# A change to a kernel

A Trainium2 kernel in Tile. Each change is traced through the code before it is run; then its result is given, and at the end why.

## The inputs

From the reference program:

~~~python
kernel_name = 'mk_conv_preact_d4_conv_nhwc128_35ac63'
~~~

The reference program's inputs, by name, type and shape:

~~~text
x: float32 [4, 56, 56, 128]
L0_conv_wq: float32 [128, 128]
L0_conv_bq: float32 [128]
L0_conv_wk: float32 [128, 128]
L0_conv_bk: float32 [128]
L0_conv_wv: float32 [128, 128]
L0_conv_bv: float32 [128]
L0_conv_wo: float32 [128, 128]
L0_conv_bo: float32 [128]
L0_conv_w1: float32 [128, 512]
L0_conv_b1: float32 [512]
L0_conv_w2: float32 [512, 128]
L0_conv_b2: float32 [128]
L0_conv_g1: float32 [128]
L0_conv_be1: float32 [128]
L0_conv_g2: float32 [128]
L0_conv_be2: float32 [128]
L1_conv_We: float32 [128, 256]
L1_conv_be: float32 [128]
L1_conv_Wn: float32 [128, 256]
L1_conv_bn: float32 [128]
L2_conv_wK: float32 [2, 1, 32, 16, 16, 2]
L2_conv_wKs: float32 [32, 1]
L2_conv_bKs: float32 [32]
L2_conv_wQ: float32 [2, 1, 32, 16, 16, 2]
L2_conv_wQs: float32 [32, 1]
L2_conv_bQs: float32 [32]
L2_conv_wV: float32 [2, 1, 32, 16, 16, 2]
L2_conv_wVs: float32 [32, 1]
L2_conv_bVs: float32 [32]
L2_conv_wP: float32 [2, 32, 1, 32, 32, 2]
L2_conv_wPs: float32 [1, 32]
L2_conv_bPs: float32 [1]
L2_conv_wM0: float32 [2, 1, 1, 32, 32, 2]
L2_conv_wM0s: float32 [1, 1]
L2_conv_bM0s: float32 [1]
L2_conv_wM1: float32 [2, 1, 1, 32, 32, 2]
L2_conv_wM1s: float32 [1, 1]
L2_conv_bM1s: float32 [1]
L2_conv_norm_g: float32 [6]
L2_conv_norm_b: float32 [6]
L3_conv_W: float32 [128, 128, 3, 1]
L3_conv_b: float32 [128]
~~~

## The kernel

This version passes the check below. Parts that the changes do not touch are left out, as marked.

~~~python
import math
from contextlib import ExitStack
import numpy as np
import concourse.bacc as bacc
import concourse.bass as bass
import concourse.tile as tile
from concourse import mybir
from concourse.bass_utils import run_bass_kernel_spmd
F32 = mybir.dt.float32
AF = mybir.ActivationFunctionType
ALU = mybir.AluOpType
AX = mybir.AxisListType
PSUM = bass.MemoryType.PSUM
DRAM = bass.MemoryType.DRAM
P = 128
B = 4
HH = 56
TOK = HH * HH
NB = 448
NBLK = TOK // NB
WIN = 49
NPAIR = TOK // (2 * WIN)
KC = 112
NKC = TOK // KC
HEADS = 32
def bc(ap, axis, n):
    ap = ap.unsqueeze(axis)
    shape = list(ap.shape)
    shape[axis] = n
    return ap.to_broadcast(shape)
def blk(j):
    return slice(j * NB, (j + 1) * NB)
class Env:
    pass
def host_constants():
    f = np.float32
    c = {}
    c["ident"] = np.eye(P, dtype=f)
# ... lines 39 to 50 left out
def make_consts(k, pool):
    nc = k.nc
    k.nident = pool.tile([P, P], F32, name="c_nident")
    nc.vector.tensor_scalar_mul(k.nident, k.ident, -1.0)
    k.ones = pool.tile([P, P], F32, name="c_ones")
    nc.vector.memset(k.ones, 1.0)
# ... lines 57 to 62 left out
def l0_host(i):
    f = np.float32
    w = {n: i["L0_conv_" + n] for n in ("wq", "wk", "wv", "wo", "w1")}
    for n in ("bq", "bk", "bv", "bo", "b2", "g1", "be1", "g2", "be2"):
# ... lines 67 to 69 left out
    for n in "qk":
        wt = np.zeros((P, 2, P), f)
        bt = np.zeros((P, 2), f)
        for p in range(2):
            for j in range(2):
                h = 2 * p + j
                wt[:, p, 64 * j:64 * j + 32] = i["L0_conv_w" + n][:, 32 * h:32 * h + 32]
# ... lines 77 to 80 left out
        w["w" + n + "2"] = wt
        w["b" + n + "2"] = bt
    return {"w0_" + n: v for n, v in w.items()}
def load_weights(k, pool, I, prefix, w=None, only=None, but=()):
    w = w or Env()
    for n, ap in I.items():
# ... lines 87 to 91 left out
def window_order(x):
    x = np.roll(x, (-3, -3), (1, 2)).reshape(B, 8, 7, 8, 7, P)
    return x.transpose(0, 5, 1, 3, 2, 4).reshape(B, P, TOK)
def group_norm_stats(k, pool, psum, xt, tag):
    nc = k.nc
    st = pool.tile([P, NBLK, 6], F32, tag=tag + "st", name="gn_st")
    for j in range(NBLK):
        nc.vector.bn_stats(st[:, j, :], xt[:, blk(j)])
    mv = pool.tile([P, 2], F32, tag=tag + "mv", name="gn_mv")
    nc.vector.bn_aggr(mv, st.rearrange("p a b -> p (a b)"))
    ps = psum.tile([P, 512], F32, tag="mm", name="gn_ps")
    nc.tensor.matmul(ps[:, 0:1], k.g4, mv[:, 0:1], start=True, stop=True)
    mr = pool.tile([P, 2], F32, tag=tag + "mr", name="gn_mr")
    nc.vector.tensor_copy(mr[:, 0:1], ps[:, 0:1])
    t = pool.tile([P, 1], F32, tag=tag + "t", name="gn_t")
    nc.vector.tensor_sub(t, mv[:, 0:1], mr[:, 0:1])
    nc.vector.tensor_mul(t, t, t)
    nc.vector.tensor_add(t, t, mv[:, 1:2])
    ps2 = psum.tile([P, 512], F32, tag="mm", name="gn_ps2")
    nc.tensor.matmul(ps2[:, 0:1], k.g4, t, start=True, stop=True)
    nc.scalar.activation(t, ps2[:, 0:1], AF.Sqrt, bias=k.eps)
    nc.vector.reciprocal(mr[:, 1:2], t)
    return mr
def apply_norm(k, out, xt, mr):
    k.nc.vector.tensor_scalar(out, xt, mr[:, 0:1], mr[:, 1:2], ALU.subtract, ALU.mult)
def layer_norm(k, pool, psum, src, dst, g, be):
    nc = k.nc
    for j0 in range(0, NBLK, 4):
        js = list(range(j0, min(j0 + 4, NBLK)))
        n = 32 * len(js)
        pv = psum.tile([P, 512], F32, tag="acc", name="ln_pv")
        for q, j in enumerate(js):
            pm = psum.tile([P, 512], F32, tag="mm", name="ln_pm")
            nc.tensor.matmul(pm[:, :NB], k.ones_c, src[:, blk(j)], start=True, stop=True)
            nc.vector.tensor_sub(dst[:, blk(j)], src[:, blk(j)], pm[:, :NB])
            sq = pool.tile([P, NB], F32, tag="sq", name="ln_sq", bufs=2)
            nc.scalar.activation(sq, dst[:, blk(j)], AF.Square)
            nc.tensor.matmul(pv[32 * q:32 * q + 32, :NB], k.ones_c[:, 0:32], sq, start=True, stop=True)
        r = pool.tile([P, NB], F32, tag="rs", name="ln_r", bufs=2)
        nc.scalar.activation(r[:n], pv[:n, :NB], AF.Sqrt, bias=k.eps[:n])
        nc.vector.reciprocal(r[:n], r[:n])
        for q, j in enumerate(js):
            pb = psum.tile([P, 512], F32, tag="mm", name="ln_pb")
            nc.tensor.matmul(pb[:, :NB], k.ones[32 * q:32 * q + 1, :], r[32 * q:32 * q + 1, :], start=True, stop=True)
            nc.vector.scalar_tensor_tensor(dst[:, blk(j)], dst[:, blk(j)], g, pb[:, :NB], ALU.mult, ALU.mult)
            nc.scalar.activation(dst[:, blk(j)], dst[:, blk(j)], AF.Identity, bias=be)
def evac(k, i, out, ps, bias):
    if i % 2:
        k.nc.scalar.activation(out, ps, AF.Identity, bias=bias)
    else:
        k.nc.vector.tensor_scalar_add(out, ps, bias)
def copy(k, i, out, ps):
    if i % 2:
        k.nc.scalar.copy(out, ps)
    else:
        k.nc.vector.tensor_copy(out, ps)
def window_attention(k, w, xw, xf):
    nc, tc = k.nc, k.tc
    scale = 1.0 / math.sqrt(32.0)
    with ExitStack() as es:
        big = es.enter_context(tc.tile_pool(name="w_big", bufs=1))
        wk = es.enter_context(tc.tile_pool(name="w_wk", bufs=2))
        ps_s = es.enter_context(tc.tile_pool(name="w_ps_s", bufs=1, space=PSUM))
        psum = es.enter_context(tc.tile_pool(name="w_ps", bufs=2, space=PSUM))
        mr = group_norm_stats(k, wk, psum, xw, "g")
        xg = big.tile([P, TOK], F32, name="w_xg")
        apply_norm(k, xg, xw, mr)
        qT = big.tile([P, TOK], F32, name="w_qT")
        kT = big.tile([P, TOK], F32, name="w_kT")
        for j in range(NBLK):
            for i, (dst, wt, bias) in enumerate(((qT, w.wq, w.bq), (kT, w.wk, w.bk))):
                pm = psum.tile([P, 512], F32, tag="mm", name="w_pm")
                nc.tensor.matmul(pm[:, :NB], wt, xg[:, blk(j)], start=True, stop=True)
                evac(k, i, dst[:, blk(j)], pm[:, :NB], bias)
        T2 = 2 * WIN
        v = big.tile([T2, NPAIR, P], F32, name="w_v")
        for p0 in range(0, NPAIR, 4):
            pm = psum.tile([P, 512], F32, tag="mm", name="w_pv")
            for i in range(4):
                nc.tensor.matmul(pm[:T2, i * P:(i + 1) * P], xg[:, (p0 + i) * T2:(p0 + i + 1) * T2], w.wv,
                                 start=True, stop=True)
            copy(k, p0 // 4, v[:, p0:p0 + 4, :].rearrange("p a c -> p (a c)"), pm[:T2, :])
        oT = big.tile([P, TOK], F32, name="w_oT")
        for p0 in range(0, NPAIR, 4):
            t0 = p0 * T2
            ss = ps_s.tile([T2, 4, 512], F32, name="w_ss")
            for i in range(4):
                ts = slice(t0 + i * T2, t0 + (i + 1) * T2)
                for h in range(4):
                    hs = slice(32 * h, 32 * h + 32)
                    nc.tensor.matmul(ss[:, h, i * T2:(i + 1) * T2], qT[hs, ts], kT[hs, ts], start=True, stop=True)
            sm = wk.tile([T2, 4, 4, T2], F32, name="w_sm")
            mask = bc(bc(k.wmask, 1, 4), 1, 4)
            nc.vector.tensor_add(sm, ss[:, :, :4 * T2].rearrange("p h (i t) -> p h i t", i=4), mask)
            smf = sm.rearrange("p h i t -> p (h i) t")
            red = wk.tile([T2, 16], F32, tag="red", name="w_max")
            nc.vector.tensor_reduce(red, smf, AX.X, ALU.max)
            nc.gpsimd.tensor_sub(smf, smf, bc(red, 2, T2))
            nc.scalar.activation(smf, smf, AF.Exp, scale=scale)
            den = wk.tile([T2, 16], F32, tag="den", name="w_den")
            nc.vector.tensor_reduce(den, smf, AX.X, ALU.add)
            nc.vector.reciprocal(den, den)
            nc.gpsimd.tensor_mul(smf, smf, bc(den, 2, T2))
            po = psum.tile([P, 512], F32, tag="mm", name="w_po")
            for i in range(4):
                pt = psum.tile([P, 4, P], F32, tag="acc", name="w_pt")
                for h in range(4):
                    nc.tensor.transpose(pt[:T2, h, :T2], sm[:, h, i, :], k.ident[:T2, :T2])
                pT = wk.tile([T2, 4, T2], F32, name="w_pT")
                copy(k, i, pT, pt[:T2, :, :T2])
                for h in range(4):
                    hs = slice(32 * h, 32 * h + 32)
                    nc.tensor.matmul(po[hs, i * T2:(i + 1) * T2], v[:, p0 + i, hs], pT[:, h, :], start=True, stop=True)
            evac(k, p0 // 4, oT[:, t0:t0 + 4 * T2], po[:, :4 * T2], w.bv)
        for j in range(NBLK):
# ... lines 207 to 212 stand in the diff
    with ExitStack() as es:
        big = es.enter_context(tc.tile_pool(name="a_big", bufs=1))
        wk = es.enter_context(tc.tile_pool(name="a_wk", bufs=3))
        psum = es.enter_context(tc.tile_pool(name="a_ps", bufs=2, space=PSUM))
        h1 = big.tile([P, TOK], F32, tag="h1", name="a_h1")
        layer_norm(k, wk, psum, xf, h1, w.g1, w.be1)
        qa = big.tile([P, 2, 2, TOK], F32, name="a_qa")
        ka = big.tile([P, 2, TOK], F32, name="a_ka")
        for i in range(2):
            nc.gpsimd.memset(qa[64 - 64 * i:128 - 64 * i, :, i, :], 0.0)
        for j in range(NBLK):
            for p in range(2):
                pm = psum.tile([P, 512], F32, tag="mm", name="a_pk")
                nc.tensor.matmul(pm[:, :NB], w.wk2[:, p, :], h1[:, blk(j)], start=True, stop=True)
                evac(k, 1, ka[:, p, blk(j)], pm[:, :NB], w.bk2[:, p:p + 1])
                pm = psum.tile([P, 512], F32, tag="mm", name="a_pq")
                nc.tensor.matmul(pm[:, :NB], w.wq2[:, p, :], h1[:, blk(j)], start=True, stop=True)
                for i in range(2):
                    o = slice(64 * i, 64 * i + 64)
                    evac(k, i, qa[o, p, i, blk(j)], pm[o, :NB], w.bq2[o, p:p + 1])
        va = big.tile([KC, NKC, 4, 64], F32, name="a_va")
        nc.gpsimd.memset(va[:, :, :, 32:64], 1.0)
        for c0 in range(0, NKC, 4):
            pm = psum.tile([P, 512], F32, tag="mm", name="a_pv")
            for i in range(4):
                nc.tensor.matmul(pm[:KC, i * P:(i + 1) * P], h1[:, (c0 + i) * KC:(c0 + i + 1) * KC], w.wv,
                                 start=True, stop=True)
            copy(k, c0 // 4, va[:, c0:c0 + 4, :, 0:32], pm[:KC, :].rearrange("p (i h d) -> p i h d", i=4, h=4))
        oT = big.tile([P, TOK], F32, tag="h1", name="a_oT")
        mx7 = big.tile([KC, NKC, 2, NBLK], F32, name="a_mx7")
        for p in range(2):
            rows = slice(0, 97)
            for c in range(NKC):
                cs = slice(c * KC, (c + 1) * KC)
                for j in range(NBLK):
                    for i in range(2):
                        pm = psum.tile([P, 512], F32, tag="mm", name="a_p1")
                        nc.tensor.matmul(pm[:KC, :NB], qa[rows, p, i, cs], ka[rows, p, blk(j)], start=True, stop=True)
                        nc.vector.tensor_reduce(mx7[:, c, i, j:j + 1], pm[:KC, :NB], AX.X, ALU.max)
            mx = wk.tile([KC, NKC, 2], F32, name="a_mx")
            nc.vector.tensor_reduce(mx, mx7, AX.X, ALU.max)
            for j in range(NBLK):
                for i in range(2):
                    r = 64 * i + 32
                    pm = psum.tile([P, 512], F32, tag="mm", name="a_pr")
# ... lines 258 to 260 left out
                    copy(k, i, qa[r:r + 1, p, i, blk(j)], pm[r:r + 1, :NB])
            for j in range(NBLK):
                po = psum.tile([P, 512], F32, tag="acc", name="a_po")
                for c in range(NKC):
                    cs = slice(c * KC, (c + 1) * KC)
                    ss = psum.tile([KC, 2, 512], F32, tag="ss", name="a_ss")
                    for i in range(2):
                        nc.tensor.matmul(ss[:, i, :NB], ka[rows, p, cs], qa[rows, p, i, blk(j)], start=True, stop=True)
                    pT = wk.tile([KC, 2, NB], F32, name="a_pT")
                    nc.scalar.activation(pT, ss[:, :, :NB], AF.Exp, scale=scale)
                    for i in range(2):
                        nc.tensor.matmul(po[64 * i:64 * i + 64, :NB], va[:, c, 2 * p + i, :], pT[:, i, :],
                                         start=(c == 0), stop=(c == NKC - 1))
                rec = wk.tile([P, NB], F32, tag="rec", name="a_rec", bufs=2)
                for i in range(2):
                    d = slice(64 * i + 32, 64 * i + 64)
                    nc.vector.reciprocal(rec[d], po[d, :NB])
                    o = slice(64 * p + 32 * i, 64 * p + 32 * i + 32)
                    nc.vector.tensor_mul(oT[o, blk(j)], po[64 * i:64 * i + 32, :NB], rec[d])
                    nc.scalar.activation(oT[o, blk(j)], oT[o, blk(j)], AF.Identity, bias=w.bv[o])
        for j in range(NBLK):
            pm = psum.tile([P, 512], F32, tag="mm", name="a_pf")
            nc.tensor.matmul(pm[:, :NB], w.wo, oT[:, blk(j)], start=True, stop=True)
            nc.vector.scalar_tensor_tensor(xf[:, blk(j)], pm[:, :NB], w.bo, xf[:, blk(j)], ALU.add, ALU.add)
RING = 28
def fast_attention(k, w, xf):
    nc, tc = k.nc, k.tc
    scale = 1.0 / math.sqrt(32.0)
    heads = [slice(32 * h, 32 * h + 32) for h in range(4)]
    half = (slice(0, 64), slice(64, 128))
    with ExitStack() as es:
        big = es.enter_context(tc.tile_pool(name="f_big", bufs=1))
        qT = big.tile([P, TOK], F32, name="f_qT")
        kT = big.tile([P, TOK], F32, name="f_kT")
        va = big.tile([P, 25, P], F32, name="f_va")
        ring = big.tile([P, RING, NB], F32, name="f_ring")
        h1 = ring[:, 0:NBLK, :].rearrange("p a n -> p (a n)")
        with tc.tile_pool(name="f_ln", bufs=2) as lk, tc.tile_pool(name="f_ps0", bufs=2, space=PSUM) as psum:
            layer_norm(k, lk, psum, xf, h1, w.g1, w.be1)
            for j in range(NBLK):
                for i, (dst, wt, bias) in enumerate(((qT, w.wq, w.bq), (kT, w.wk, w.bk))):
                    pm = psum.tile([P, 512], F32, tag="mm", name="f_pq")
                    nc.tensor.matmul(pm[:, :NB], wt, h1[:, blk(j)], start=True, stop=True)
                    evac(k, i, dst[:, blk(j)], pm[:, :NB], bias)
            for c0 in range(0, 25, 4):
                pm = psum.tile([P, 512], F32, tag="mm", name="f_pv")
                n = min(4, 25 - c0)
                for i in range(n):
                    c = c0 + i
                    for o in half if c == 24 else (slice(0, P),):
                        nc.tensor.matmul(pm[o, i * P:(i + 1) * P], h1[:, c * P:min(c * P + P, TOK)], w.wv,
                                         start=True, stop=True)
                copy(k, c0 // 4, va[:, c0:c0 + n, :].rearrange("p a c -> p (a c)"), pm[:, :n * P])
        wk = es.enter_context(tc.tile_pool(name="f_wk", bufs=2))
        ps = es.enter_context(tc.tile_pool(name="f_ps", bufs=1, space=PSUM))
        oT = big.tile([P, TOK], F32, name="f_oT")
# ... lines 317 to 323 left out
        def sums(j, c, acc):
            e, a = (nc.gpsimd, "p") if c % 3 == 0 else (nc.vector, "d")
            before = acc.get(a)
            if before is None:
                acc[a] = slots(j, c)
                return
            acc[a] = acc.setdefault(a + "sum", wk.tile([P, 4, NB], F32, tag="acc" + a, name="f_acc" + a)
                                    if a + "sum" not in acc else None)
            e.tensor_add(acc[a], before, slots(j, c))
        def values(j, c, po, p24):
            for h in range(4):
                o = half[h % 2] if c == 24 else slice(0, P)
                p = p24[o, h // 2, :] if c == 24 else slots(j, c)[:, h, :]
                nc.tensor.matmul(po[heads[h], :NB], va[o, c, heads[h]], p, start=(c == 0), stop=(c == 24))
        def finish(j, raw, acc, p24, pd):
            for a in "dp":
                for h in range(4):
                    nc.tensor.matmul(pd[heads[h], 0, :NB], k.ones[:, 0:32], acc[a][:, h, :], start=(a == "d"), stop=False)
            for h in range(4):
                o = half[h % 2]
                nc.tensor.matmul(pd[heads[h], 0, :NB], k.ones[o, 0:32], p24[o, h // 2, :], start=False, stop=True)
            den = wk.tile([P, NB], F32, name="f_den")
            nc.vector.tensor_copy(den, pd[:, 0, :NB])
            nc.vector.reciprocal(den, den)
            nc.vector.tensor_mul(oT[:, blk(j)], raw, den)
# ... lines 349 to 356 left out
        with tc.manual_schedule(engines={mybir.EngineType.PE}):
            for j in range(NBLK):
                po = ps.tile([P, 512], F32, tag="po", name="f_po")
                raw = wk.tile([P, NB], F32, name="f_raw")
                acc, t, done = {}, 0, 0
                while t < 96:
                    turn, slot = n % 2, (96 * j + t) % RING
                    m = min((4, 3)[turn], RING - slot, 96 - t)
                    ss = bank(turn)
                    for i in range(m):
                        c, h = divmod(t + i, 4)
                        nc.tensor.matmul(ss[:, i, :NB], kT[heads[h], c * P:(c + 1) * P], qT[heads[h], blk(j)],
                                         start=True, stop=True)
                    nc.scalar.activation(ring[:, slot:slot + m, :], ss[:, :m, :NB], AF.Exp, scale=scale)
                    t += m
                    while 4 * (done + 1) <= t:
                        sums(j, done, acc)
                        late.append((n + 2, values, j, done, po, None))
                        done += 1
                    n += 1
                    flush()
                ss = bank(n % 2)
                for h in range(4):
                    nc.tensor.matmul(ss[half[h % 2], h // 2, :NB], kT[heads[h], 24 * P:TOK], qT[heads[h], blk(j)],
                                     start=True, stop=True)
                p24 = wk.tile([P, 2, NB], F32, name="f_p24")
                nc.scalar.activation(p24, ss[:, 0:2, :NB], AF.Exp, scale=scale)
                late.append((n + 2, values, j, 24, po, p24))
                late.append((n + 2, nc.vector.tensor_copy, raw, po[:, :NB]))
                late.append((n + 5, finish, j, raw, acc, p24))
                n += 1
                flush()
            flush(True)
        for j in range(NBLK):
            pm = ps.tile([P, 512], F32, tag="po", name="f_pf")
            nc.tensor.matmul(pm[:, :NB], w.wo, oT[:, blk(j)], start=True, stop=True)
            nc.vector.scalar_tensor_tensor(xf[:, blk(j)], pm[:, :NB], w.bvo, xf[:, blk(j)], ALU.add, ALU.add)
def attention_bias(k, w, pool):
    with k.tc.tile_pool(name="b_ps", bufs=1, space=PSUM) as psum:
        w.bvo = pool.tile([P, 1], F32, name="w_bvo")
# ... lines 397 to 428 stand in the diff
    N = 8 * WIN
    with ExitStack() as es:
        big = es.enter_context(tc.tile_pool(name="m_big", bufs=1))
        wk = es.enter_context(tc.tile_pool(name="m_wk", bufs=2))
        psum = es.enter_context(tc.tile_pool(name="m_ps", bufs=2, space=PSUM))
        y = big.tile([P, TOK], F32, name="m_y")
        layer_norm(k, wk, psum, xf, y, w.g2, w.be2)
        for wi in range(8):
            ts = slice(wi * N, (wi + 1) * N)
            hT = wk.tile([P, 4, N], F32, name="m_hT")
            for f in range(4):
                ph = psum.tile([P, 512], F32, tag="mm", name="m_ph")
                nc.tensor.matmul(ph[:, :N], w.w1[:, f * P:(f + 1) * P], y[:, ts], start=True, stop=True)
                nc.scalar.activation(hT[:, f, :], ph[:, :N], AF.Gelu, bias=w.b1[:, f:f + 1])
            po = psum.tile([P, 512], F32, tag="acc", name="m_po")
            for f in range(4):
                nc.tensor.matmul(po[:, :N], w.w2[:, f, :], hT[:, f, :], start=(f == 0), stop=(f == 3))
            nc.vector.scalar_tensor_tensor(xf[:, ts], po[:, :N], w.b2, xf[:, ts], ALU.add, ALU.add)
            a = xf[:, ts].rearrange("p (w i j) -> p w i j", w=8, i=7)
            x = xw[:, ts].rearrange("p (w i j) -> p w i j", w=8, i=7)
            for i0, i1 in (((0, 7),) if wi < 7 else ((0, 4), (4, 7))):
                r0 = (7 * wi + 3 + i0) % HH
                rows = x1[:, r0:r0 + i1 - i0, :]
                nc.gpsimd.tensor_add(
                    rows[:, :, 3:52].rearrange("p i (w j) -> p w i j", w=7), a[:, 0:7, i0:i1, :], x[:, 0:7, i0:i1, :])
                nc.gpsimd.tensor_add(rows[:, :, 52:56], a[:, 7, i0:i1, 0:4], x[:, 7, i0:i1, 0:4])
                nc.gpsimd.tensor_add(rows[:, :, 0:3], a[:, 7, i0:i1, 4:7], x[:, 7, i0:i1, 4:7])
EDGE_TURNS = "ddpddpdpddpddp"
def edge_layer(k, w, x1):
    nc, tc = k.nc, k.tc
    xf = x1.rearrange("p l n -> p (l n)")
    nd = 4 * EDGE_TURNS.count("d")
    quarters = [slice(32 * q, 32 * q + 32) for q in range(4)]
    with ExitStack() as es:
        big = es.enter_context(tc.tile_pool(name="e_big", bufs=1))
        wk = es.enter_context(tc.tile_pool(name="e_wk", bufs=2))
        psum = es.enter_context(tc.tile_pool(name="e_ps", bufs=2, space=PSUM))
        mr = group_norm_stats(k, wk, psum, xf, "g")
        xg = big.tile([P, TOK], F32, name="e_xg")
        apply_norm(k, xg, xf, mr)
        for j in range(NBLK):
            pa = psum.tile([P, 512], F32, tag="pa", name="e_pa")
            nc.tensor.matmul(pa[:, :NB], w.W1, xg[:, blk(j)], start=True, stop=True)
            a = wk.tile([P, NB], F32, name="e_a")
            nc.scalar.copy(a, pa[:, :NB])
            pc = psum.tile([P, 512], F32, tag="mm", name="e_pc")
            nc.tensor.matmul(pc[:, :NB], w.W2, xg[:, blk(j)], start=True, stop=True)
            c = wk.tile([P, 8, HH], F32, name="e_c")
            nc.vector.tensor_scalar(c.rearrange("p l m -> p (l m)"), pc[:, :NB], w.be, -1.0, ALU.add, ALU.mult)
            rest = wk.tile([P, 8], F32, name="e_rest")
            nc.vector.tensor_reduce(rest, c[:, :, 0:nd], AX.X, ALU.add)
            nc.vector.tensor_scalar_mul(rest, rest, -1.0)
            acc = psum.tile([P, 4, 512], F32, name="e_acc", bufs=1)
            at = {"d": 0, "p": nd}
            for g, e in enumerate(EDGE_TURNS):
                t = wk.tile([P, 4, 8, HH], F32, tag="e_" + e, name="e_t" + e, bufs=4 if e == "d" else 3)
                cm = bc(c[:, :, at[e]:at[e] + 4].rearrange("p l m -> p m l"), 3, HH)
                at[e] += 4
                if e == "d":
                    am = bc(pa[:, :NB].rearrange("p (l n) -> p l n", l=8), 1, 4)
                    nc.vector.tensor_tensor(t, am, cm, ALU.max)
                else:
                    nc.gpsimd.tensor_sub(t, bc(a.rearrange("p (l n) -> p l n", l=8), 1, 4), cm)
                    tf = t.rearrange("p m l n -> p (m l n)")
                    nc.scalar.activation(tf, tf, AF.Relu)
                for q in range(4):
                    for r, o in enumerate(quarters):
                        nc.tensor.matmul(acc[quarters[q], r, :NB], k.ident[o, o],
# ... lines 497 to 499 left out
            nc.scalar.copy(sums, acc[:, :, :NB])
            po = psum.tile([P, 512], F32, tag="mm", name="e_po")
            nc.tensor.matmul(po[:, :NB], w.Wn[:, 0, :], xg[:, blk(j)], start=True, stop=False)
            nc.tensor.matmul(po[:, :NB].rearrange("p (l n) -> p l n", l=8), w.Wn[:, 1, :], bc(rest, 2, HH),
                             start=False, stop=False)
            for r in range(4):
                nc.tensor.matmul(po[:, :NB], w.Wnq[:, r, :], sums[:, r, :], start=False, stop=(r == 3))
            o = wk.tile([P, NB], F32, name="e_o")
            nc.scalar.activation(o, po[:, :NB], AF.Relu, bias=w.bn)
            nc.vector.tensor_add(xf[:, blk(j)], xf[:, blk(j)], o)
# ... lines 510 to 524 left out
def l2_constants():
# ... lines 526 to 530 left out
    def fh(freqs, scale):
# ... lines 532 to 535 left out
        return np.stack([np.stack(x, 1), np.stack(ix, 1)], 1) * scale
    def pad(m):
        return np.concatenate([m, np.zeros(m.shape[:-1] + (64 - m.shape[-1],))], -1)
    s = math.sqrt(ND) / NPIX
# ... lines 540 to 545 left out
    c["fs"] = np.stack([pad(fh(RS, s)), pad(fh(RS, s * math.sqrt(2)))], 1)
    fr = [pad(fh(RR, v))[:, 0] for v in (s * math.sqrt(2), s)]
# ... lines 548 to 556 left out
    for ri in range(2):
        for n, r in enumerate(RS):
# ... lines 559 to 563 left out
    for ri in range(2):
        for n, r in enumerate((12, 13, 40, 41)):
# ... lines 566 to 570 left out
def l2_host(i):
# ... lines 572 to 579 left out
    for x, n in enumerate("QK"):
        v = g["w" + n][:, 0]
        v = np.concatenate([v[0][:, :12], v[1]], 1).transpose(1, 3, 2, 0)
        for j, r in enumerate(RS):
# ... lines 584 to 598 left out
    for x, rows in enumerate((at, other)):
# ... lines 600 to 631 left out
    for n in ("M0", "M1"):
        m = rows(g["w" + n][:, :, 0])[0].transpose(0, 2, 1).copy()
# ... lines 634 to 638 left out
def image_norm(k, pool, psum, src, dst, gain, keep=None):
    nc = k.nc
    s = pool.tile([P, HH], F32, tag="in_s", name="in_s")
    nc.vector.tensor_reduce(s, src, AX.X, ALU.add)
    pm = psum.tile([P, 512], F32, tag="mm", name="in_pm")
    nc.tensor.matmul(pm[:, :HH], k.ones_px, s, start=True, stop=True)
    nc.vector.tensor_sub(dst, src, bc(pm[:, :HH], 2, HH))
    sq = pool.tile([P, HH, HH], F32, tag="in_sq", name="in_sq", bufs=1)
# ... lines 647 to 649 left out
    pv = psum.tile([P, 512], F32, tag="mm", name="in_pv")
# ... lines 651 to 664 left out
        ps = psum.tile([P, 512], F32, tag="mm", name="rd_ps")
# ... lines 666 to 672 left out
def spectra(k, w, st, x2d, xad):
# ... lines 674 to 676 left out
    with ExitStack() as es:
        big = es.enter_context(tc.tile_pool(name="s_big", bufs=1))
        wk = es.enter_context(tc.tile_pool(name="s_wk", bufs=2))
        psum = es.enter_context(tc.tile_pool(name="s_ps", bufs=3, space=PSUM))
        for b in range(B):
            x2 = wk.tile([P, HH, HH], F32, name="s_x2")
            nc.sync.dma_start(x2, x2d[b])
            mr = group_norm_stats(k, wk, psum, x2.rearrange("p t h -> p (t h)"), "g")
# ... lines 685 to 696 left out
                    ps = psum.tile([P, 512], F32, tag="acc", name="s_ps")
# ... lines 698 to 708 left out
                ps = psum.tile([P, 512], F32, tag="acc", name="s_px")
# ... lines 710 to 718 left out
        wk = es.enter_context(tc.tile_pool(name="d_wk", bufs=1))
# ... lines 720 to 762 left out
def attention_weights(k, I, w, st):
    nc, tc = k.nc, k.tc
    with ExitStack() as es:
        big = es.enter_context(tc.tile_pool(name="q_big", bufs=1))
        wk = es.enter_context(tc.tile_pool(name="q_wk", bufs=2))
# ... lines 768 to 785 left out
        with tc.tile_pool(name="q_ps0", bufs=2, space=PSUM) as psum:
# ... lines 787 to 795 left out
        with tc.tile_pool(name="q_ps", bufs=1, space=PSUM) as psum:
            for bp in range(2):
# ... lines 798 to 801 left out
                acc = psum.tile([P, 4, 512], F32, name="q_acc")
                def add(u, x, rows, b2, start=False, stop=False):
# ... lines 804 to 838 left out
        with tc.tile_pool(name="q_ps1", bufs=2, space=PSUM) as psum:
            at = st.AT.rearrange("p (i f) b t -> p b i f t", f=2)
            for b in range(B):
                for i0 in range(0, 8, 4):
                    pt = psum.tile([P, 4, P], F32, name="q_pt")
# ... lines 844 to 859 left out
def attend(k, st, dd):
    nc, tc = k.nc, k.tc
    with ExitStack() as es:
        dk = es.enter_context(tc.tile_pool(name="u_dk", bufs=3))
        wk = es.enter_context(tc.tile_pool(name="u_wk", bufs=2))
        psum = es.enter_context(tc.tile_pool(name="u_ps", bufs=2, space=PSUM))
        for g in range(4):
            cs = slice(8 * g, 8 * g + 8)
            for n in (1, 2, 0):
# ... lines 869 to 875 left out
                for bp in range(2):
# ... lines 877 to 885 left out
                    po = psum.tile([P, 512], F32, tag="acc", name="u_po")
# ... lines 887 to 910 left out
def attended_rows(k, st, yd):
    nc, tc = k.nc, k.tc
    with tc.tile_pool(name="r_wk", bufs=2) as wk, tc.tile_pool(name="r_ps", bufs=4, space=PSUM) as psum:
        for bp in range(2):
            yr = wk.tile([112, 2, 32, HH], F32, name="r_y")
            for c0 in range(0, 32, 4):
                pt = psum.tile([P, 4, P], F32, name="r_pt")
# ... lines 918 to 922 left out
def mix_weights(k, st, pool):
# ... lines 924 to 926 left out
    with tc.tile_pool(name="x_wk", bufs=1) as wk, tc.tile_pool(name="x_ps", bufs=1, space=PSUM) as psum:
# ... lines 928 to 934 left out
        pm = psum.tile([1, B, HH], F32, name="x_pm")
# ... lines 936 to 961 left out
def sample_output(k, w, st, b, pools, x2d, xad, yd, out):
    nc = k.nc
    big, wk, psum = pools
# ... lines 965 to 967 left out
        return psum.tile([P, 512], F32, tag=tag, name="o_" + tag)
    def factor(var, gain, name):
        r = wk.tile([P, HH], F32, tag=name, name="o_" + name)
        nc.scalar.activation(r, var, AF.Sqrt, bias=k.eps)
# ... lines 972 to 974 left out
    def squares(ps, j, n, t):
        sq = wk.tile([P, NB], F32, tag="sq", name="o_sq")
        p = t.shape[0]
        nc.scalar.activation(sq[:p].rearrange("p (a b) -> p a b", a=t.shape[1]), t, AF.Square)
        nc.tensor.matmul(ps[:, :NB], (k.ones_px if n == NBLK else k.ones)[:p, :], sq[:p], start=(j == 0), stop=(j == n - 1))
    def variance(ps, inner):
        var = wk.tile([P, HH], F32, tag="var", name="o_var")
        s = ps[:, :NB].rearrange("p (t h) -> p t h", t=HH) if inner else ps[:, :NB].rearrange("p (c t) -> p t c", t=HH)
        nc.vector.tensor_reduce(var, s, AX.X, ALU.add)
# ... lines 984 to 991 left out
    def spectrum(src):
        z = big.tile([HH, 2, 32, HH], F32, tag="z", name="o_z")
        for i, t0 in enumerate(range(0, HH, 8)):
# ... lines 995 to 998 left out
            copy(k, 0 if i % 3 == 2 else 1, z.rearrange("p r c t -> p (r c) t")[:, :, t0:t0 + 8],
                 ps[:HH].rearrange("p (t f) -> p f t", t=8))
        return z
    def weighted(z, m, dc=None):
        y = big.tile([112, 32, HH], F32, tag="y", name="o_y", bufs=3)
        pq = bank("st")
        for c0 in range(0, 32, 8):
            ts = []
            for x in range(2):
# ... lines 1008 to 1012 left out
                nc.vector.tensor_mul(t, ps[:112, :NB].rearrange("p (c t) -> p c t", c=8), bc(m[:, x, c0:c0 + 8], 2, HH))
# ... lines 1014 to 1019 left out
    def image_blocks(y):
        for j in range(NBLK):
            v = wk.tile([64, NB], F32, tag="v", name="o_v")
            nc.scalar.copy(v, image_rows(y, 8 * j, 8))
# ... lines 1024 to 1027 left out
    nc.sync.dma_start(x, x2d[b])
# ... lines 1029 to 1038 left out
    for j in range(NBLK):
        nc.scalar.copy(flat(v)[:, blk(j)], image_rows(y, 8 * j, 8))
# ... lines 1041 to 1043 left out
    for j in range(NBLK):
        hs = slice(8 * j, 8 * j + 8)
# ... lines 1046 to 1051 left out
        squares(pq, j, NBLK, att[:, :, hs])
# ... lines 1053 to 1068 left out
    nc.vector.tensor_mul(t1, att, bc(fs, 2, HH))
# ... lines 1070 to 1075 left out
    nc.vector.tensor_mul(y, y, bc(f3[:112], 1, 32))
    nc.gpsimd.tensor_mul(att, att, bc(f1, 2, HH))
# ... lines 1078 to 1080 left out
    for j, pw in image_blocks(y):
        nc.vector.tensor_add(flat(t1)[:, blk(j)], flat(t1)[:, blk(j)], pw)
        nc.scalar.activation(flat(g)[:, blk(j)], flat(t1)[:, blk(j)], AF.Gelu, bias=w.bg)
# ... lines 1084 to 1092 left out
    nc.vector.tensor_mul(y, y, bc(f4[:112], 1, 32))
# ... lines 1094 to 1096 left out
    for j, pw in image_blocks(y):
        nc.vector.scalar_tensor_tensor(flat(t1)[:, blk(j)], flat(g)[:, blk(j)], w.ms[:, 2:3], pw, ALU.mult, ALU.add)
        sq = wk.tile([P, NB], F32, tag="sq", name="o_sq2")
        nc.scalar.activation(sq, flat(t1)[:, blk(j)], AF.Square)
        nc.vector.tensor_reduce(s2[:, 8 * j:8 * j + 8], sq.rearrange("p (t h) -> p t h", t=8), AX.X, ALU.add)
# ... lines 1102 to 1107 left out
    gs = wk.tile([P, NBLK, 6], F32, tag="gs", name="o_gs")
    for j in range(NBLK):
        tj = t1[:, 8 * j:8 * j + 8, :]
        nc.vector.tensor_mul(tj, tj, bc(f5[:, 8 * j:8 * j + 8], 2, HH))
        nc.vector.scalar_tensor_tensor(flat(x)[:, blk(j)], flat(t1)[:, blk(j)], w.bo, flat(x)[:, blk(j)], ALU.add, ALU.add)
        nc.vector.bn_stats(gs[:, j, :], flat(x)[:, blk(j)])
    yield
    mr = group_norm_factors(k, wk, bank, gs)
# ... lines 1116 to 1118 left out
    apply_norm(k, n, x, mr)
    nl = wk.tile([P, HH + 2], F32, tag="nl", name="o_nl")
    nc.vector.tensor_reduce(nl, a, AX.X, ALU.add)
    pn = bank("st")
    for j in range(NBLK):
        nc.tensor.matmul(pn[:, :NB], k.ident, flat(n)[:, blk(j)], start=(j == 0), stop=(j == NBLK - 1))
    na = wk.tile([P, 3, HH], F32, tag="na", name="o_na")
    nc.vector.tensor_reduce(na[:, 1, :], pn[:, :NB].rearrange("p (l a) -> p a l", l=8), AX.X, ALU.add)
    nc.vector.tensor_sub(na[:, 0, :], na[:, 1, :], n[:, HH - 1, :])
    nc.vector.tensor_sub(na[:, 2, :], na[:, 1, :], n[:, 0, :])
    ps = bank("z")
# ... lines 1130 to 1137 left out
    nc.gpsimd.tensor_add(o, bc(s12[:, 0, :], 2, HH), bc(s12[:, 1, :], 1, HH))
    yield
    for j in range(NBLK):
# ... lines 1141 to 1144 left out
        nc.tensor.matmul(pw[:, :NB], k.ident, flat(o)[:, blk(j)], start=False, stop=True)
# ... lines 1146 to 1152 left out
def group_norm_factors(k, pool, bank, st):
# ... lines 1154 to 1156 left out
    ps = bank("st")
    nc.tensor.matmul(ps[:, 0:1], k.g4, mv[:, 0:1], start=True, stop=True)
    mr = pool.tile([P, 2], F32, tag="mr", name="gf_mr")
    nc.vector.tensor_copy(mr[:, 0:1], ps[:, 0:1])
    t = pool.tile([P, 1], F32, tag="gt", name="gf_t")
    nc.vector.tensor_sub(t, mv[:, 0:1], mr[:, 0:1])
    nc.vector.tensor_mul(t, t, t)
    nc.vector.tensor_add(t, t, mv[:, 1:2])
    ps = bank("st")
    nc.tensor.matmul(ps[:, 0:1], k.g4, t, start=True, stop=True)
    nc.scalar.activation(t, ps[:, 0:1], AF.Sqrt, bias=k.eps)
    nc.vector.reciprocal(mr[:, 1:2], t)
    return mr
def outputs(k, w, st, x2d, xad, yd, out):
    tc = k.tc
    with ExitStack() as es:
        pools = [es.enter_context(tc.tile_pool(name=n, bufs=2)) for n in ("o_big", "o_wk")]
        pools.append(es.enter_context(tc.tile_pool(name="o_ps", bufs=2, space=PSUM)))
        samples = [sample_output(k, w, st, b, pools, x2d, xad, yd, out) for b in range(B)]
        turn, live = 0, []
        while samples or live:
            if samples and turn % 10 == 0:
                live.append(samples.pop(0))
            live = [g for g in live if next(g, 0) is None]
            turn += 1
def l3_host(i):
    return {"w3_W": i["L3_conv_W"][:, :, :, 0].transpose(1, 2, 0), "w3_b": i["L3_conv_b"].reshape(P, 1)}
def build(k, C, I, out):
    nc, tc = k.nc, k.tc
    with ExitStack() as es:
        cp = es.enter_context(tc.tile_pool(name="const", bufs=1))
        dp = es.enter_context(tc.tile_pool(name="dram", bufs=1, space=DRAM))
        load_consts(k, cp, {n: C[n] for n in ("ident", "g4", "wmask")})
        make_consts(k, cp)
        x2d = dp.tile([B, P, HH, HH], F32, name="x2d")
        xad = dp.tile([B, P, HH, HH], F32, name="xad")
        yd = dp.tile([B, 112, 32, HH], F32, name="yd")
        dd = dp.tile([3, 4, 2, 16, NB], F32, name="dd")
        with tc.tile_pool(name="w01", bufs=1) as wp, tc.tile_pool(name="io", bufs=1) as io:
# ... lines 1196 to 1206 stand in the diff
                edge_layer(k, w1, x1)
# ... lines 1208 to 1217 stand in the diff
        w2 = load_weights(k, l2p, I, "w2_", but=("V", "Vrev", "P", "qk", "qkr", "qk4", "eye"))
        load_weights(k, l2p, I, "w3_", w2)
        st = Env()
        st.norm = l2p.tile([P, B, 2, HH], F32, name="norm")
        st.AbT = l2p.tile([HH, B, HH], F32, name="AbT")
        value_weights(k, I, w2, dd)
        with tc.tile_pool(name="xh", bufs=1) as xp:
            st.xh = xp.tile([112, B, 2, 32, HH], F32, name="xh")
            st.AT = xp.tile([112, 16, B, 64], F32, name="AT")
            with tc.tile_pool(name="sp", bufs=1) as sp:
                st.S = sp.tile([P, 2, 16, 64], F32, name="S")
                st.iS = sp.tile([P, 2, 16, 64], F32, name="iS")
                st.R = sp.tile([P, 2, 17, 64], F32, name="R")
                st.apart = dp.tile([8, 16, B, 64], F32, name="apart")
                spectra(k, w2, st, x2d, xad)
                attention_weights(k, I, w2, st)
            ys = ExitStack()
            rp = ys.enter_context(tc.tile_pool(name="y", bufs=1, side="right"))
            st.y = rp.tile([P, 2, 32, 2, HH], F32, name="y")
            attend(k, st, dd)
        attended_rows(k, st, yd)
        ys.close()
        mix_weights(k, st, l2p)
        conv_weights(k, w2, l2p)
        outputs(k, w2, st, x2d, xad, yd, out)
def kernel(**inputs):
    i = {n: np.asarray(v) for n, v in inputs.items()}
    arrays = {"in_x": window_order(i["x"])}
    for host in (l0_host, l1_host, l2_host, l3_host):
        arrays.update({"in_" + n: v for n, v in host(i).items()})
    arrays.update({"const_" + n: v for n, v in {**host_constants(), **l2_constants()}.items()})
    arrays = {n: np.ascontiguousarray(v) for n, v in arrays.items()}
    nc = bacc.Bacc("TRN2", target_bir_lowering=False, num_devices=1)
    aps = {n: nc.dram_tensor(n, a.shape, mybir.dt.from_np(a.dtype), kind="ExternalInput").ap() for n, a in arrays.items()}
    out = nc.dram_tensor("out", (B, P, HH, HH), F32, kind="ExternalOutput").ap()
    with tile.TileContext(nc) as tc:
        k = Env()
        k.nc, k.tc = nc, tc
# ... lines 1256 to 1259 left out
~~~

## The check

Each version is built for the chip and then run in the instruction-level simulator with its race detector on. The run must end, and the outputs must be finite and agree with the reference within bounds. A version can fail by a data race, a semaphore race, a deadlock, NaN or inf, wrong values, a read of memory that it has not written, or a refusal by the build. The simulator fills memory that was never written with NaN and refuses most reads of bytes that still belong to an earlier tile. Tile gives a tile its slot at its first write; tiles of one tag take their slots in the order in which the code first writes them, while other ready work may be reordered; a deadlock over slots is found when the kernel is built.

## Change 1, to the kernel above

~~~diff
--- before.py
+++ after.py
@@ -207,6 +207,78 @@
             pm = psum.tile([P, 512], F32, tag="mm", name="w_pf")
             nc.tensor.matmul(pm[:, :NB], w.wo, oT[:, blk(j)], start=True, stop=True)
             evac(k, j, xf[:, blk(j)], pm[:, :NB], w.bo)
+PAIRS = 6
+UNIT = 3
+def fast_windows(k, w, xw, xf, mr):
+    nc, tc = k.nc, k.tc
+    scale = 1.0 / math.sqrt(32.0)
+    heads = [slice(32 * h, 32 * h + 32) for h in range(4)]
+    T2 = 2 * WIN
+    with ExitStack() as es:
+        big = es.enter_context(tc.tile_pool(name="w_big", bufs=1))
+        wk = es.enter_context(tc.tile_pool(name="w_wk", bufs=2))
+        ps_s = es.enter_context(tc.tile_pool(name="w_ps_s", bufs=1, space=PSUM))
+        psum = es.enter_context(tc.tile_pool(name="w_ps", bufs=2, space=PSUM))
+        xg = big.tile([P, TOK + 16], F32, name="w_xg")
+        qT = big.tile([P, TOK], F32, name="w_qT")
+        kT = big.tile([P, TOK + 16], F32, name="w_kT")
+        v = big.tile([P, NPAIR, 4, 33], F32, name="w_v")
+        for t in (xg, kT):
+            nc.gpsimd.memset(t[:, TOK:], 0.0)
+        nc.gpsimd.memset(v[:, :, :, 32:33], 1.0)
+        for j in range(NBLK):
+            apply_norm(k, xg[:, blk(j)], xw[:, blk(j)], mr)
+            for i, (dst, wt, bias) in enumerate(((qT, w.wq, w.bq), (kT, w.wk, w.bk))):
+                pm = psum.tile([P, 512], F32, tag="mm", name="w_pm")
+                nc.tensor.matmul(pm[:, :NB], wt, xg[:, blk(j)], start=True, stop=True)
+                evac(k, 1, dst[:, blk(j)], pm[:, :NB], bias)
+        for p0 in range(0, NPAIR, 4):
+            pm = psum.tile([P, 512], F32, tag="mm", name="w_pv")
+            for i in range(4):
+                for par in range(2):
+                    t = (p0 + i) * T2 + par * WIN
+                    nc.tensor.matmul(pm[64 * par:64 * par + 64, i * P:(i + 1) * P], xg[:, t:t + 64], w.wv,
+                                     start=True, stop=True)
+            nc.vector.tensor_copy(v[:, p0:p0 + 4, :, 0:32], pm.rearrange("p (a h d) -> p a h d", a=4, h=4))
+        o = big.tile([P, NPAIR, P], F32, name="w_o")
+        oT = big.tile([P, TOK], F32, name="w_oT")
+        for p0 in range(0, NPAIR, PAIRS):
+            m = min(PAIRS, NPAIR - p0)
+            ss = ps_s.tile([P, 4, 512], F32, name="w_ss")
+            for i in range(m):
+                for h in range(4):
+                    for par in range(2):
+                        t = (p0 + i) * T2 + par * WIN
+                        nc.tensor.matmul(ss[64 * par:64 * par + 64, h, i * WIN:(i + 1) * WIN], kT[heads[h], t:t + 64],
+                                         qT[heads[h], t:t + WIN], start=True, stop=True)
+            pT = wk.tile([P, 4, PAIRS * WIN + 16], F32, name="w_pT")
+            nc.gpsimd.memset(pT[:, :, m * WIN:m * WIN + 16], 0.0)
+            nc.scalar.activation(pT[:, :, :m * WIN], ss[:, :, :m * WIN], AF.Exp, scale=scale)
+            for i0 in range(0, m, UNIT):
+                n = min(UNIT, m - i0)
+                po = psum.tile([P, 512], F32, tag="acc", name="w_po")
+                for i in range(n):
+                    for h in range(4):
+                        for par in range(2):
+                            r = slice(64 * par, 64 * par + WIN)
+                            c = (4 * i + h) * 33
+                            nc.tensor.matmul(po[64 * par:64 * par + 64, c:c + 33], pT[r, h, (i0 + i) * WIN:(i0 + i) * WIN + 64],
+                                             v[r, p0 + i0 + i, h, :], start=True, stop=True)
+                p4 = po[:, :n * 132].rearrange("p (a h d) -> p a h d", a=n, h=4)
+                rec = wk.tile([P, UNIT, 4], F32, name="w_rec")
+                nc.vector.reciprocal(rec[:, :n], p4[:, :, :, 32])
+                nc.vector.tensor_mul(o[:, p0 + i0:p0 + i0 + n, :].rearrange("p a (h d) -> p a h d", h=4), p4[:, :, :, 0:32],
+                                     bc(rec[:, :n], 3, 32))
+        for p0 in range(0, NPAIR, 4):
+            pt = psum.tile([P, 4, P], F32, tag="mm", name="w_pt")
+            for i in range(4):
+                nc.tensor.transpose(pt[:, i, :], o[:, p0 + i, :], k.ident)
+            copy(k, p0 // 4, oT[:, p0 * T2:(p0 + 4) * T2].rearrange("p (a b t) -> p a b t", a=4, b=2),
+                 pt.rearrange("p a (b t) -> p a b t", b=2)[:, :, :, :WIN])
+        for j in range(NBLK):
+            pm = psum.tile([P, 512], F32, tag="mm", name="w_pf")
+            nc.tensor.matmul(pm[:, :NB], w.wo, oT[:, blk(j)], start=True, stop=True)
+            evac(k, j, xf[:, blk(j)], pm[:, :NB], w.bvo)
 def global_attention(k, w, xf):
     nc, tc = k.nc, k.tc
     scale = 1.0 / math.sqrt(32.0)
@@ -397,32 +469,63 @@
         ps = psum.tile([P, 512], F32, name="b_p")
         k.nc.tensor.matmul(ps[:, 0:1], w.wo, w.bv, start=True, stop=True)
         k.nc.vector.tensor_add(w.bvo, ps[:, 0:1], w.bo)
+def input_norms(k, I, pool):
+    nc, tc = k.nc, k.tc
+    k.mr = pool.tile([P, B, 2], F32, name="mr0")
+    k.longest = pool.tile([1, 1], F32, name="longest")
+    with tc.tile_pool(name="i_wk", bufs=2) as wk, tc.tile_pool(name="i_ps", bufs=2, space=PSUM) as psum:
+        pl = psum.tile([112, B, 28], F32, name="i_pl", bufs=1)
+        for b in range(B):
+            x = wk.tile([P, TOK], F32, name="i_x", bufs=3)
+            nc.sync.dma_start(x, I["x"][b])
+            mr = group_norm_stats(k, wk, psum, x, "g")
+            nc.vector.tensor_copy(k.mr[:, b, :], mr)
+            nc.vector.tensor_mul(mr[:, 0:1], mr[:, 0:1], mr[:, 1:2])
+            nc.vector.tensor_scalar_mul(mr[:, 0:1], mr[:, 0:1], -1.0)
+            nc.scalar.activation(x, x, AF.Square, bias=mr[:, 0:1], scale=mr[:, 1:2])
+            for c in range(28):
+                nc.tensor.matmul(pl[:, b, c:c + 1], x[:, 112 * c:112 * c + 112], k.ones[:, 0:1], start=True, stop=True)
+        top = wk.tile([112, 1], F32, name="i_top")
+        nc.vector.tensor_reduce(top, pl.rearrange("p b c -> p (b c)"), AX.X, ALU.max)
+        pt = psum.tile([P, 512], F32, tag="mm", name="i_pt")
+        nc.tensor.matmul(pt[0:1, :112], top, k.ident[:112, :112], start=True, stop=True)
+        nc.vector.tensor_reduce(k.longest, pt[0:1, :112], AX.X, ALU.max)
 def scores_are_small(k, w, pool, limit=64.0):
     nc, tc = k.nc, k.tc
     with tc.tile_pool(name="z_wk", bufs=2) as wk, tc.tile_pool(name="z_ps", bufs=1, space=PSUM) as psum:
-        length = wk.tile([1, 2, 4], F32, name="z_len", bufs=1)
-        for i, (wt, bias) in enumerate(((w.wq, w.bq), (w.wk, w.bk))):
-            sq = wk.tile([P, P], F32, name="z_sq")
-            nc.vector.tensor_scalar_mul(sq, wt, w.g1)
-            nc.vector.tensor_mul(sq, sq, sq)
-            ps = psum.tile([1, 2, P], F32, name="z_p")
-            nc.tensor.matmul(ps[:, 0, :], k.ones[:, 0:1], sq, start=True, stop=True)
-            ps2 = psum.tile([1, P], F32, name="z_p2")
-            nc.tensor.matmul(ps2, w.be1, wt, start=True, stop=False)
-            nc.tensor.matmul(ps2, bias, k.ident, start=False, stop=True)
-            both = wk.tile([1, 2, P], F32, name="z_both")
-            nc.scalar.activation(both[:, 0, :], ps[:, 0, :], AF.Copy, scale=float(P))
-            nc.scalar.activation(both[:, 1, :], ps2, AF.Square)
-            norm = wk.tile([1, 2, 4], F32, name="z_norm")
-            nc.vector.tensor_reduce(norm, both.rearrange("p a (h d) -> p a h d", h=4), AX.X, ALU.add)
-            nc.scalar.activation(norm, norm, AF.Sqrt)
-            nc.vector.tensor_add(length[:, i, :], norm[:, 0, :], norm[:, 1, :])
-        top = wk.tile([1, 4], F32, name="z_top")
-        nc.vector.tensor_mul(top, length[:, 0, :], length[:, 1, :])
-        most = wk.tile([1, 1], F32, name="z_most")
-        nc.vector.tensor_reduce(most, top, AX.X, ALU.max)
+        most = wk.tile([1, 2], F32, name="z_most", bufs=1)
+        for layer in range(2):
+            length = wk.tile([1, 2, 4], F32, name="z_len")
+            for i, (wt, bias) in enumerate(((w.wq, w.bq), (w.wk, w.bk))):
+                sq = wk.tile([P, P], F32, name="z_sq")
+                if layer:
+                    nc.vector.tensor_scalar_mul(sq, wt, w.g1)
+                    nc.vector.tensor_mul(sq, sq, sq)
+                else:
+                    nc.vector.tensor_mul(sq, wt, wt)
+                ps = psum.tile([1, 2, P], F32, name="z_p")
+                nc.tensor.matmul(ps[:, 0, :], k.ones[:, 0:1], sq, start=True, stop=True)
+                ps2 = psum.tile([1, P], F32, name="z_p2")
+                if layer:
+                    nc.tensor.matmul(ps2, w.be1, wt, start=True, stop=False)
+                nc.tensor.matmul(ps2, bias, k.ident, start=not layer, stop=True)
+                both = wk.tile([1, 2, P], F32, name="z_both")
+                if layer:
+                    nc.scalar.activation(both[:, 0, :], ps[:, 0, :], AF.Copy, scale=float(P))
+                else:
+                    nc.vector.tensor_scalar_mul(both[:, 0, :], ps[:, 0, :], k.longest)
+                nc.scalar.activation(both[:, 1, :], ps2, AF.Square)
+                norm = wk.tile([1, 2, 4], F32, name="z_norm")
+                nc.vector.tensor_reduce(norm, both.rearrange("p a (h d) -> p a h d", h=4), AX.X, ALU.add)
+                nc.scalar.activation(norm, norm, AF.Sqrt)
+                nc.vector.tensor_add(length[:, i, :], norm[:, 0, :], norm[:, 1, :])
+            top = wk.tile([1, 4], F32, name="z_top")
+            nc.vector.tensor_mul(top, length[:, 0, :], length[:, 1, :])
+            nc.vector.tensor_reduce(most[:, layer:layer + 1], top, AX.X, ALU.max)
+        top = wk.tile([1, 1], F32, name="z_top1")
+        nc.vector.tensor_reduce(top, most, AX.X, ALU.max)
         k.small = pool.tile([1, 1], mybir.dt.int32, name="z_small")
-        nc.vector.tensor_scalar(k.small, most, limit * math.sqrt(32.0), None, ALU.is_lt)
+        nc.vector.tensor_scalar(k.small, top, limit * math.sqrt(32.0), None, ALU.is_lt)
         return nc.values_load(k.small[0:1, 0:1], min_val=0, max_val=1)
 def mlp(k, w, xf, xw, x1):
     nc, tc = k.nc, k.tc
@@ -1196,11 +1299,12 @@
             w0 = load_weights(k, wp, I, "w0_")
             w1 = load_weights(k, wp, I, "w1_")
             attention_bias(k, w0, wp)
-            def first_layers(attention, x, to):
+            input_norms(k, I, wp)
+            def first_layers(windows, attention, x, to):
                 xw = io.tile([P, TOK], F32, name="xw")
                 nc.sync.dma_start(xw, x)
                 xf = io.tile([P, TOK], F32, name="xf")
-                window_attention(k, w0, xw, xf)
+                windows(k, w0, xw, xf)
                 attention(k, w0, xf)
                 x1 = io.tile([P, HH, HH], F32, name="x1")
                 mlp(k, w0, xf, xw, x1)
@@ -1208,10 +1312,10 @@
                 nc.sync.dma_start(to, x1)
             with tc.If(scores_are_small(k, w0, wp) > 0) as small:
                 for b in range(B):
-                    first_layers(fast_attention, I["x"][b], x2d[b])
+                    first_layers(lambda *a: fast_windows(*a, k.mr[:, b, :]), fast_attention, I["x"][b], x2d[b])
             with small.Else():
                 with tc.For_i(0, B, 1) as b:
-                    first_layers(global_attention, I["x"][bass.ds(b, 1)].rearrange("b p t -> (b p) t"),
+                    first_layers(window_attention, global_attention, I["x"][bass.ds(b, 1)].rearrange("b p t -> (b p) t"),
                                  x2d[bass.ds(b, 1)].rearrange("b p l n -> (b p) l n"))
         l2p = es.enter_context(tc.tile_pool(name="l2", bufs=1))
         load_consts(k, l2p, {n: C[n] for n in C if n not in ("ident", "g4", "wmask")})
~~~

### Trace

**Step 1. The diff by hunks.**
- Hunk 1 adds `fast_windows`: SBUF `xg`, `qT`, `kT`, `v`, `o`, `oT`, `pT`, `rec`; PSUM `ss` (4 banks, one buffer), tags `mm` and `acc` (2 banks each).
- Hunk 2 adds `input_norms` (`k.mr`, `k.longest`, PSUM `pl` and tag `mm`) and makes `scores_are_small` loop over two layers.
- Hunk 3 gives `first_layers` a `windows` argument and calls `input_norms` beforehand.
- Hunk 4 passes a lambda over `fast_windows` in the `If` branch and `window_attention` in the `Else` branch.

**Step 2. Names and calls.** `windows(k, w0, xw, xf)` reaches `fast_windows(k, w, xw, xf, mr)` with `mr = k.mr[:, b, :]`. The lambda is called inside the same trip, so `b` is right. `k.mr[:, b, :]` is written for each `b` by `nc.vector.tensor_copy(k.mr[:, b, :], mr)` ahead of the branch. `w.bvo` comes from `attention_bias(k, w0, wp)`, which stands above. Every name has a writer.

**Step 3. `input_norms`.** PSUM use is one bank for `pl` (4*28 = 112 floats) plus two for `mm`. Chunk c = 27 ends at 112*28 = 3136 = TOK. Each matmul gives [112, 1] from 112 stationary columns and `k.ones[:, 0:1]`, so all of `pl` is written before the reduce. `pt[0:1, :112]` transposes `top` by the identity. The activation's bias and scale are both [P, 1], which ScalarE takes. `mr` is copied to `k.mr` before it is altered, on the same engine and with Tile tracking the tile. Legal and written.

**Step 4. `scores_are_small`.** For layer 0, `start=not layer` is True on the only matmul into `ps2`; for layer 1 the `be1` matmul starts and the bias one adds. `k.longest` is a [1, 1] scalar against a [1, P] operand on one partition. Both columns of `most` are written before the last reduce. `z_len` has two buffers for two trips. This closes.

**Step 5. Bounds of the 64-wide reads.** The last window starts at t = 31*98 + 49 = 3087, and t + 64 = 3151. `xg` and `kT` hold 3152 columns, and `nc.gpsimd.memset(t[:, TOK:], 0.0)` fills the tail. No unwritten byte is read there.

**Step 6. PSUM in `fast_windows`.** Banks: 4 + 2 + 2 = 8, exactly the eight available. In `ss`, head h reads row group 32h and writes bank h, so one bank sees one row tile. Columns reach 6*49 = 294. All 128 partitions are written, 0-63 by par 0 and 64-127 by par 1. In `po`, par 0 uses rows from 0 and writes quadrants 0-1; par 1 uses rows from 64 and writes quadrants 2-3. These are two row tiles in one bank, which could be a bank conflict. The Trainium skill's PSUM page reports the measured collision for different row tiles in one bank and quadrant; here the quadrants are disjoint, and AWS lets different column tiles share a bank. Every matmul is a complete start/stop group on its own columns, so cleared bits lose no sum. 3*132 = 396 columns fit in 512.

**Step 7. `v` and `pT` contents.** `pm` is [P, 512] = 4*4*32, copied into `v[..., 0:32]`; column 32 is 1.0 from the memset. Contraction rows are `slice(64 * par, 64 * par + WIN)`, 49 real keys. `pT` takes `exp` in columns 0 to 49m - 1 and zeros in 49m to 49m + 15. For m = 6 the last stationary slice is columns 245 to 308, within 0 to 309. For the last group, p0 = 30 and m = 2: slice 49 to 112, within 0 to 113. No stale bytes.

**Step 8. What do the extra output rows of `po` hold?** The stationary slice has 64 columns, but a window has 49 queries. Output row 64*par + q comes from `pT` column (i0+i)*49 + q. For i0 = 0, i = 0, rows 49-63 come from the next pair's columns, which hold positive exponentials, so their denominator is positive. For i0 = 3, i = 2 (pair 5 of 6), rows 49-63 come from columns 294-308. The memset wrote 294-309 with 0.0. Column 32 of `v` is 1.0, so the denominator is the sum of 49 products 0*1, exactly 0.

**Step 9. Who reads that zero?** `nc.vector.reciprocal(rec[:, :n], p4[:, :, :, 32])` spans all 128 partitions, including 49-63 and 113-127. It gives 1/0 = inf there. Next, `nc.vector.tensor_mul(o[...], p4[:, :, :, 0:32], bc(rec[:, :n], 3, 32))` multiplies numerators that are also exactly 0 by inf: NaN in `o` on those rows for pairs 5, 11, 17, 23, 29 and 31. No line clamps the denominator or narrows the rows.

**Step 10. Does the NaN stay in discarded rows?** `nc.tensor.transpose(pt[:, i, :], o[:, p0 + i, :], k.ident)` reads all 128 rows of `o`. The Trainium skill's TensorE page describes a transpose as `out = in.T @ identity` in transpose mode. Computed as products, NaN times 0 is NaN and every column of the pair is spoiled, so `oT`, `xf` and the output follow. Moved unchanged, the NaN would sit in columns 49-63 and 113-127 of `pt`, and the copy's `[:, :, :, :WIN]` would drop them. The Trainium skill does not say how NaN behaves there. Even then inf and NaN exist on the way, in `rec` and `o`.

**Step 11. Remaining places.** `tensor_mul` has one PSUM input and one SBUF input, as required. The `oT` copy has matching shapes [P, 4, 2, 49]. `w_big` is 12608*2 + 12544*2 + 16896 + 16384 = 83584 bytes per partition, with no clear space threat. Tag order has no cycle: `po` is drained by the reciprocal and multiply of its own trip.

**Step 12. Weighing.** The zero denominator arises on every schedule once the fast branch runs, first at p0 = 0, i0 = 3. The branch choice depends on data, but the fast branch is the one that bounded scores select. No race, refusal or deadlock was found ahead of it. The likely outcome is inf followed by NaN; the remaining route to a pass is a pass-through transpose together with a check that ignores the intermediate values.

Verdict before the run: it produces NaN or inf (chance of passing: 17 in 100).

### Result

The version produced NaN or inf.

~~~text
NonfiniteError: w_rec_736 has 3840 nonfinite elements, 7.8125%
~~~

## Trying a fix

Steps 8 and 9 found this. The reciprocal leaves 30 rows times 4 heads infinite in `rec`; read through `bc(rec[:, :n], 3, 32)`, that is 3840 of 128*3*4*32 = 49152, or 7.8125%. The padding must be positive, so `memset` writes 1.0.

~~~diff
--- before.py
+++ after.py
@@ -253,5 +253,5 @@
                                          qT[heads[h], t:t + WIN], start=True, stop=True)
             pT = wk.tile([P, 4, PAIRS * WIN + 16], F32, name="w_pT")
-            nc.gpsimd.memset(pT[:, :, m * WIN:m * WIN + 16], 0.0)
+            nc.gpsimd.memset(pT[:, :, m * WIN:m * WIN + 16], 1.0)
             nc.scalar.activation(pT[:, :, :m * WIN], ss[:, :, :m * WIN], AF.Exp, scale=scale)
             for i0 in range(0, m, UNIT):
~~~

Each padded row now sums 49 products of 1 and 1, so its denominator is 49, and its numerator is a finite sum of values. The transpose then meets only finite data, and `:WIN` drops these rows. No space, order or count changes. What remains is a fault that the early stop hid, in the later `oT` copy, the projection or the other samples; the printed shapes there agree, so a pass is likely. Chance of passing: 90 in 100.

The patched version passed the check.

The run confirms that ones in the padding remove the inf and that no further fault stops the kernel in the simulator; the patched version was not run on a chip. The patch cures the fault and gives up neither overlap nor any part of the change. "The padding must be positive" is too strict: a nonzero constant of ordinary size would do, as would a clamped denominator before the reciprocal.

## Why change 1 failed

The rule: a spare row that goes through a full-width reciprocal and then a full-width multiply needs a nonzero denominator, even where its result is cut away later. It follows from the code's arithmetic: the 1.0 column of `v` turns each denominator into a plain sum of `pT`, so on the spare rows of the last pair of each group the fill value decides it.

Before the change, `window_attention` worked on exactly `T2` rows, and its denominators summed exponentials after the row maximum was subtracted, so each was at least about 1.

Chip harm is unclear and not run: 0×inf would put NaN in `o`, and whether the transpose keeps it in its own column is open.

The trace in hindsight. Steps 8 and 9 decided it, and both hold. The first result settles that the fast branch ran, since `w_rec` exists only in `fast_windows`, and that the check objects to the intermediate inf. It leaves step 10's doubt open: how a transpose carries NaN; the patched version gives the transpose no NaN from these rows. The trace named no second fault, and the passing run showed none.

To carry over. When a change pads an operand so that matmuls emit spare rows, follow those rows through every full-width division: a zero pad that is harmless in a sum becomes inf when that sum is a denominator, even if the rows are later cut away.
